# A change to a kernel

A Trainium2 kernel in Tile for eight cores. Each change is traced through the code before it is run; then its result is given, and at the end why.

## The inputs

From the reference program:

~~~python
kernel_name = 'mk_perceiver_d1_seqx_r2_32679e'
~~~

The reference program's inputs, by name, type and shape, before any split over the cores:

~~~text
x: bfloat16 [8, 128, 512]
ctx_1024: bfloat16 [8, 2048, 512]
L0_xattn_wq: bfloat16 [512, 512]
L0_xattn_bq: bfloat16 [512]
L0_xattn_wk: bfloat16 [512, 512]
L0_xattn_bk: bfloat16 [512]
L0_xattn_wv: bfloat16 [512, 512]
L0_xattn_bv: bfloat16 [512]
L0_xattn_wo: bfloat16 [512, 512]
L0_xattn_bo: bfloat16 [512]
L0_attn_Wq: bfloat16 [1024, 512]
L0_attn_Wk: bfloat16 [1024, 512]
L0_attn_Wv: bfloat16 [1024, 512]
L0_attn_Wo: bfloat16 [512, 1024]
L0_attn_lq1: bfloat16 [16, 32]
L0_attn_lk1: bfloat16 [16, 32]
L0_attn_lq2: bfloat16 [16, 32]
L0_attn_lk2: bfloat16 [16, 32]
L0_attn_rms_scale: bfloat16 [64]
L0_ffn_gate_w: bfloat16 [512, 8]
L0_ffn_gate_b: bfloat16 [8]
L0_ffn_expert_w: bfloat16 [8, 512, 512]
L0_ffn_expert_b: bfloat16 [8, 512]
~~~

## The kernel

This version passes the check below.

~~~python
from concourse import mybir
import concourse.bass as bass
from concourse.masks import make_identity
FP = mybir.dt.float32
BF = mybir.dt.bfloat16
AF = mybir.ActivationFunctionType
ALU = mybir.AluOpType
AX = mybir.AxisListType
ET = mybir.EngineType
CORES = ("core_a", "core_b", "hbm")
def input_shard_spec():
    return {"x": (CORES, None, None), "ctx_1024": (CORES, None, None)}
def kernel(tc, ins, outs):
    nc = tc.nc
    with tc.tile_pool(name="sb", bufs=1) as sb, tc.tile_pool(name="rot", bufs=2) as rot, \
            tc.tile_pool(name="ps", bufs=1, space=bass.MemoryType.PSUM) as ps:
        with tc.manual_schedule(engines={ET.PE, ET.DVE, ET.Activation, ET.Pool}):
            fin = compute(tc, nc, ins, sb, rot, ps)
        every = sb.tile([128, 2, 8, 256], BF, name="every", tag="PT2")
        with tc.collective(replica_groups=[list(range(8))], shared_outs=[every[:]], sems=2) as cc:
            for i in range(2):
                cc.remote_dma_broadcast_einops(every[:, i], fin[i][:], remote_sem=cc.sems[i], repeat="R p f -> S p R f")
            for i in range(2):
                cc.wait_inc(cc.sems[i], 16, acquire=[every[:, i]])
                nc.sync.dma_start(out=outs[0][:, :, i * 256:(i + 1) * 256].rearrange("r p f -> p r f"), in_=every[:, i])
def compute(tc, nc, ins, sb, rot, ps):
    x_d = ins["x"][0]
    ctx_d = ins["ctx_1024"][0]
    D, NCH = 512, 4
    SC = 32.0 ** -0.5
    V_, A_, G_, mm = nc.vector, nc.scalar, nc.gpsimd, nc.tensor.matmul
    def wtile(shape=(128, 512), dt=FP):
        return ps.tile(list(shape), dt, name="w", tag="w", bufs=2)
    def stile(shape=(128, 512), dt=FP):
        return ps.tile(list(shape), dt, name="s", tag="s", bufs=5)
    def otile(shape=(128, 512), dt=FP):
        return ps.tile(list(shape), dt, name="o", tag="o", bufs=1)
    def hslice(i):
        return slice(i * 256, (i + 1) * 256)
    def load_T(name, src, pieces=1):
        rows, cols = src.shape
        t = sb.tile([128, cols // 128, rows], BF, name=name, tag=name)
        r = rows // pieces
        for i in range(pieces):
            nc.sync.dma_start_transpose(out=t[:, :, i * r:(i + 1) * r], in_=src[i * r:(i + 1) * r, :])
        return t
    zz = sb.tile([128, 512], BF, name="zz")
    V_.memset(zz[:], 0.0)
    x_sb = sb.tile([128, D], BF, name="x_sb")
    A_.dma_start(out=x_sb[:], in_=x_d)
    A_.preload_act_table_set("natural_log_exp_and_others")
    bqk = sb.tile([128, 2, 4], BF, name="bqk")
    wk_d = ins["L0_xattn_wk"]
    wkT = sb.tile([128, 4, 512], BF, name="wkT")
    nc.sync.dma_start_transpose(out=wkT[:, :, 0:256], in_=wk_d[0:256, :])
    cT = [load_T("cT0", ctx_d[0:512, :])]
    with nc.allow_non_contiguous_dma(reason="small bias"):
        nc.sync.dma_start(out=bqk[:, 1], in_=ins["L0_xattn_bk"].rearrange("(m p) -> p m", p=128))
        nc.sync.dma_start_transpose(out=wkT[:, :, 256:512], in_=wk_d[256:512, :])
        wvT = load_T("wvT", ins["L0_xattn_wv"][:, :])
        wqT = load_T("wqT", ins["L0_xattn_wq"][:, :])
        nc.sync.dma_start(out=bqk[:, 0], in_=ins["L0_xattn_bq"].rearrange("(m p) -> p m", p=128))
    for c in range(1, NCH):
        cT.append(load_T(f"cT{c}", ctx_d[c * 512:(c + 1) * 512, :]))
    woT = load_T("woT", ins["L0_xattn_wo"][:, :])
    aqT = load_T("aqT", ins["L0_attn_Wq"][:, :])
    akT = load_T("akT", ins["L0_attn_Wk"][:, :])
    avT = load_T("avT", ins["L0_attn_Wv"][:, :])
    aoT = load_T("aoT", ins["L0_attn_Wo"][:, :])
    ident = sb.tile([128, 128], BF, name="ident")
    make_identity(nc, ident[:])
    V = [sb.tile([128, 16, 33], BF, name=f"V{i}") for i in range(16)]
    for i in range(16):
        G_.memset(V[i][:, :, 32:33], 1.0)
    maskn = sb.tile([128, 4, 128], BF, name="maskn")
    G_.memset(maskn[:], 0.0)
    G_.affine_select(out=maskn[:], in_=maskn[:], pattern=[[0, 4], [1, 128]], compare_op=ALU.is_ge,
                     fill=-30000.0, base=0, channel_multiplier=-1)
    maskf = maskn[:].rearrange("p a b -> p (a b)")
    bo_r = sb.tile([1, D], BF, name="bo_r")
    G_.dma_start(out=bo_r[:], in_=ins["L0_xattn_bo"].rearrange("(o d) -> o d", o=1))
    bv_bc = sb.tile([128, D], BF, name="bv_bc")
    G_.dma_start(out=bv_bc[:], in_=ins["L0_xattn_bv"].rearrange("(o d) -> o d", o=1).broadcast_to([128, D]))
    lq = []
    for n in ("lq1", "lk1", "lq2", "lk2"):
        t = sb.tile([1, 16, 32], BF, name=n)
        G_.dma_start(out=t[:], in_=ins["L0_attn_" + n].rearrange("(o h) d -> o h d", o=1))
        lq.append(t)
    identn = sb.tile([128, 128], BF, name="identn")
    G_.tensor_scalar(identn[:], ident[:], -1.0, None, op0=ALU.mult)
    gb_r = sb.tile([1, 8], BF, name="gb_r")
    G_.dma_start(out=gb_r[:], in_=ins["L0_ffn_gate_b"].rearrange("(o d) -> o d", o=1))
    gw = sb.tile([128, 4, 8], BF, name="gw")
    G_.dma_start(out=gw[:], in_=ins["L0_ffn_gate_w"].rearrange("(k p) e -> p k e", p=128))
    eb = sb.tile([8, D], BF, name="eb")
    G_.dma_start(out=eb[:], in_=ins["L0_ffn_expert_b"][:, :])
    rs = sb.tile([128, 1], BF, name="rs")
    for i in range(2):
        G_.dma_start(out=rs[i * 64:(i + 1) * 64], in_=ins["L0_attn_rms_scale"].rearrange("(p o) -> p o", o=1))
    pr = []
    for a, b in ((0, 1), (2, 3)):
        t = rot.tile([1, 16, 32], FP, name="pr", tag="t2")
        G_.tensor_tensor(out=t[:], in0=lq[a][:], in1=lq[b][:], op=ALU.mult)
        pr.append(t)
    eps = sb.tile([128, 1], FP, name="eps")
    V_.memset(eps[:], 1e-5)
    ones1 = sb.tile([1, 128], FP, name="ones1")
    V_.memset(ones1[:], 1.0)
    ones1b = sb.tile([1, 128], BF, name="ones1b")
    V_.memset(ones1b[:], 1.0)
    onec = sb.tile([128, 1], BF, name="onec")
    V_.memset(onec[:], 1.0)
    def warm(s, n):
        for _ in range(n):
            mm(s[:], lhsT=zz[:, 0:128], rhs=zz[:], start=True, stop=False, skip_group_check=True)
    def fill_mask(s):
        mm(s[:], lhsT=ident[:], rhs=maskf, start=True, stop=False, skip_group_check=True)
    def ln_stats(parts, name):
        st = sb.tile([128, len(parts), 6], FP, name=name + "st")
        mv = sb.tile([128, 2], FP, name=name + "mv")
        rstd = sb.tile([128, 1], FP, name=name + "rs")
        for i, p in enumerate(parts):
            V_.bn_stats(out=st[:, i], in_=p)
        V_.bn_aggr(out=mv[:], in_=st[:])
        A_.activation(rstd[:], mv[:, 1:2], AF.Ln, bias=eps[:], scale=1.0)
        A_.activation(rstd[:], rstd[:], AF.Exp, scale=-0.5)
        return mv, rstd
    def ln_apply_T(parts, mv, rstd, name):
        h = sb.tile([128, 512], BF, name=name + "h", tag="lnh")
        hT = sb.tile([128, 4, 128], BF, name=name + "hT", tag="lnhT")
        xc = sb.tile([128, 256], FP, name=name + "xc", tag="lnxc")
        nmr = sb.tile([128, 1], FP, name=name + "nmr")
        V_.tensor_scalar(xc[:], parts[0], mv[:, 0:1], None, op0=ALU.subtract)
        V_.scalar_tensor_tensor(out=nmr[:], in0=mv[:, 0:1], scalar=-1.0, in1=rstd[:], op0=ALU.mult, op1=ALU.mult)
        V_.tensor_scalar(h[:, hslice(0)], xc[:], rstd[:], None, op0=ALU.mult)
        A_.activation(h[:, hslice(1)], parts[1], AF.Identity, bias=nmr[:], scale=rstd[:])
        for i in range(2):
            p = (otile, stile)[i]((128, 2, 128), BF)
            for k in range(2):
                kk = i * 2 + k
                nc.tensor.transpose(p[:, k], h[:, kk * 128:(kk + 1) * 128], ident[:])
            V_.tensor_copy(hT[:, 2 * i:2 * i + 2], p[:])
        return hT
    warm(stile(), 9)
    qT = sb.tile([128, 4, 128], BF, name="qT")
    KT = [[sb.tile([128, 512], BF, name=f"KT{c}_{m}") for m in range(4)] for c in range(NCH)]
    PTc = [sb.tile([128, 16, 4, 128], BF, name=f"PT{c}", tag=f"PT{c}") for c in range(NCH)]
    bqkf = sb.tile([128, 2, 4], FP, name="bqkf")
    def K_mm(g):
        c, m = divmod(g, 4)
        kp = stile() if g < 2 else wtile()
        for k in range(4):
            mm(kp[:], lhsT=wkT[:, k, m * 128:(m + 1) * 128], rhs=cT[c][:, k], start=(k == 0), stop=(k == 3))
        return kp
    def K_unit(g, kp=None):
        c, m = divmod(g, 4)
        kp = kp or K_mm(g)
        if g < 4:
            A_.activation(KT[c][m][:], kp[:], AF.Identity, bias=bqkf[:, 1, m:m + 1])
        else:
            V_.tensor_scalar(KT[c][m][:], kp[:], bqkf[:, 1, m:m + 1], None, op0=ALU.add)
    def V_unit(kt):
        c, t = divmod(kt, 4)
        vp = wtile()
        for k in range(4):
            mm(vp[:], lhsT=cT[c][:, k, t * 128:(t + 1) * 128], rhs=wvT[:, k], start=(k == 0), stop=(k == 3))
        V_.tensor_tensor(out=V[kt][:, :, 0:32], in0=vp[:].rearrange("p (h d) -> p h d", d=32),
                         in1=bv_bc[:].rearrange("p (h d) -> p h d", d=32), op=ALU.add)
    def S_batch(g):
        c, m = divmod(g, 4)
        s = [stile() for _ in range(4)]
        for t in range(4):
            for j in range(4):
                r = slice(32 * j, 32 * j + 32)
                mm(s[j][:, t * 128:(t + 1) * 128], lhsT=KT[c][m][r, t * 128:(t + 1) * 128],
                   rhs=qT[r, m], start=True, stop=True)
        for j in range(4):
            A_.activation(PTc[c][:, m * 4 + j], s[j][:].rearrange("p (a b) -> p a b", b=128), AF.Exp, scale=SC)
    O = [None, None]
    okf = sb.tile([128, 64], BF, name="okf")
    okv = sb.tile([128, 64], FP, name="okv")
    okc = sb.tile([128, 64], FP, name="okc")
    rl = okv[:, 0:16].unsqueeze(2)
    def clamp(a, b):
        G_.tensor_scalar(okc[:, a:b], okv[:, a:b], 2.0 ** -60, 2.0 ** 60, op0=ALU.max, op1=ALU.min)
    def PV_unit(kt, g=0, heads=range(8)):
        c, t = divmod(kt, 4)
        if O[g] is None:
            O[g] = (otile, stile)[g]()
        for hh in heads:
            h = g * 8 + hh
            mm(O[g][:, hh * 33:(hh + 1) * 33], lhsT=PTc[c][:, h, t], rhs=V[kt][:, h],
               start=(kt == 0 and hh == 0), stop=(kt == 15), skip_group_check=True)
    mv, rstd = ln_stats([x_sb[:]], "ln1")
    kp01 = [K_mm(0), K_mm(1)]
    h1T = ln_apply_T([x_sb[:, hslice(0)], x_sb[:, hslice(1)]], mv, rstd, "ln1")
    V_.tensor_copy(bqkf[:, 1], bqk[:, 1])
    K_unit(0, kp01[0])
    K_unit(1, kp01[1])
    K_unit(2)
    K_unit(3)
    V_unit(0)
    V_.tensor_copy(bqkf[:, 0], bqk[:, 0])
    qp = stile((128, 4, 128))
    for m in range(4):
        for k in range(4):
            mm(qp[:, m], lhsT=wqT[:, k, m * 128:(m + 1) * 128], rhs=h1T[:, k], start=(k == 0), stop=(k == 3))
    V_.tensor_tensor(out=qT[:], in0=qp[:], in1=bqkf[:, 0].unsqueeze(2).broadcast_to([128, 4, 128]), op=ALU.add)
    V_unit(1)
    plan = ["V2 V3", "K4 V4", "K5 V5", "K6 V6", "K7 V7", "K8 V8", "K9 P0 P1 P2", "K10 V9", "K11 V10", "K12 V11",
            "K13 P3 P4 P5", "K14 V12", "K15 V13", "V14 P6 P7 P8", "V15 P9 P10 P11", ""]
    for g in range(16):
        S_batch(g)
        for u in plan[g].split():
            {"K": K_unit, "V": V_unit, "P": PV_unit}[u[0]](int(u[1:]))
        if g == 6:
            sm = [sb.tile([1, 16], FP, name=f"sm{i}") for i in range(2)]
            ex = [sb.tile([1, 16], FP, name=f"ex{i}") for i in range(2)]
            V_.reduce_sum(out=sm[0][:], in_=pr[0][:], axis=AX.X)
        if g == 7:
            V_.reduce_sum(out=sm[1][:], in_=pr[1][:], axis=AX.X)
        if g == 9:
            for i in range(2):
                A_.activation(ex[i][:], sm[i][:], AF.Exp)
        if g == 10:
            rsf = sb.tile([128, 1], FP, name="rsf")
            V_.tensor_scalar(rsf[:], rs[:], 1.0 - 0.8, None, op0=ALU.mult)
            lam1 = sb.tile([1, 2, 16], FP, name="lam1")
            V_.scalar_tensor_tensor(out=lam1[:, 0], in0=ex[0][:], scalar=0.8, in1=ex[1][:], op0=ALU.add, op1=ALU.subtract)
            V_.scalar_tensor_tensor(out=lam1[:, 1], in0=lam1[:, 0], scalar=-1.0, in1=lam1[:, 0], op0=ALU.mult, op1=ALU.max)
            V_.tensor_scalar(lam1[:, 1], lam1[:, 1], 1.0, None, op0=ALU.add)
            V_.reciprocal(lam1[:, 1], lam1[:, 1])
    ewt = [sb.tile([128, 4, 4, 512], BF, name=f"ew{i}", tag=f"PT{i}") for i in range(2)]
    ew = [ewt[e // 4][:, e % 4] for e in range(8)]
    for e in range(8):
        nc.sync.dma_start(out=ew[e], in_=ins["L0_ffn_expert_w"][e].rearrange("(k p) d -> p k d", p=128))
    co = sb.tile([128, 16, 32], BF, name="co")
    cof = co[:].rearrange("p h d -> p (h d)")
    coT = sb.tile([128, 4, 128], BF, name="coT")
    xw = [wtile((128, 256)) for _ in range(2)]
    def resid(i):
        mm(xw[i][:], lhsT=ident[:], rhs=x_sb[:, hslice(i)], start=True, stop=False, skip_group_check=True)
        mm(xw[i][:], lhsT=ones1b[:], rhs=bo_r[:, hslice(i)], start=False, stop=False, skip_group_check=True)
    def norm(g):
        og = O[g][:, 0:264].rearrange("p (h d) -> p h d", d=33)
        hs = slice(g * 8, g * 8 + 8)
        V_.reciprocal(rl[:, hs], og[:, :, 32:33])
        V_.tensor_tensor(out=co[:, hs], in0=og[:, :, 0:32], in1=rl[:, hs].broadcast_to([128, 8, 32]), op=ALU.mult)
    def tr(g):
        p = otile((128, 2, 128), BF)
        for k in range(2):
            kk = g * 2 + k
            nc.tensor.transpose(p[:, k], cof[:, kk * 128:(kk + 1) * 128], ident[:])
        V_.tensor_copy(coT[:, 2 * g:2 * g + 2], p[:])
    def wo(hg, i):
        mm(xw[i][:], lhsT=coT[:, hg], rhs=woT[:, hg, hslice(i)], start=False, stop=(hg == 3), skip_group_check=True)
    for kt in range(8):
        PV_unit(kt, 1)
    for kt in range(12, 16):
        PV_unit(kt, 0)
    norm(0)
    for kt in range(8, 12):
        PV_unit(kt, 1)
    for kt in range(12, 16):
        PV_unit(kt, 1, range(4))
    tr(0)
    for kt in range(12, 16):
        PV_unit(kt, 1, range(4, 8))
    norm(1)
    clamp(0, 16)
    resid(0)
    resid(1)
    lam2 = sb.tile([128, 2, 16], FP, name="lam2")
    lps = stile((128, 2, 16))
    mm(lps[:], lhsT=ones1[:], rhs=lam1[:], start=True, stop=True)
    A_.activation(lam2[:], lps[:], AF.Copy)
    lam, la = lam2[:, 0], lam2[:, 1]
    tr(1)
    S2 = [stile() for _ in range(4)]
    for i in range(2):
        wo(0, i)
        wo(1, i)
    for i in range(2):
        wo(2, i)
        wo(3, i)
    xwa = [p[:] for p in xw]
    mv, rstd = ln_stats(xwa, "ln2")
    for j in (0, 1, 2, 3, 0, 1, 2, 3):
        fill_mask(S2[j])
    h2T = ln_apply_T(xwa, mv, rstd, "ln2")
    x1h = sb.tile([128, D], BF, name="x1h")
    x1l = sb.tile([128, D], BF, name="x1l")
    for i in range(2):
        A_.activation(x1h[:, hslice(i)], xw[i][:], AF.Copy)
        V_.tensor_tensor(out=x1l[:, hslice(i)], in0=xw[i][:], in1=x1h[:, hslice(i)], op=ALU.subtract)
    aq = sb.tile([128, 8, 128], BF, name="aq")
    ak = sb.tile([128, 8, 128], BF, name="ak")
    V2 = sb.tile([128, 1024], BF, name="V2")
    P2 = sb.tile([128, 8, 4, 128], BF, name="P2", tag="PT3")
    def qk_unit(half, dst, w, pt, eng):
        p = pt((128, 4, 128))
        for kh in range(2):
            for mi in range(4):
                m = half * 4 + mi
                for k in range(2 * kh, 2 * kh + 2):
                    mm(p[:, mi], lhsT=w[:, k, m * 128:(m + 1) * 128], rhs=h2T[:, k],
                       start=(k == 0 and mi == 0), stop=(k == 3), skip_group_check=True)
        if eng is A_:
            A_.activation(dst[:, half * 4:half * 4 + 4], p[:], AF.Copy)
        else:
            V_.tensor_copy(dst[:, half * 4:half * 4 + 4], p[:])
    def v_unit(half, pt):
        p = pt()
        for k in range(4):
            mm(p[:], lhsT=h2T[:, k], rhs=avT[:, k, half * 512:(half + 1) * 512], start=(k == 0), stop=(k == 3))
        V_.tensor_tensor(out=V2[:, half * 512:(half + 1) * 512].rearrange("p (h d) -> p h d", d=64),
                         in0=p[:].rearrange("p (h d) -> p h d", d=64),
                         in1=la[:, half * 8:half * 8 + 8].unsqueeze(2).broadcast_to([128, 8, 64]), op=ALU.mult)
    def s2_unit(half, S):
        for mi in range(4):
            for j in range(4):
                r = slice(32 * j, 32 * j + 32)
                m = half * 4 + mi
                mm(S[j][:, mi * 128:(mi + 1) * 128], lhsT=ak[r, m], rhs=aq[r, m], start=False, stop=(mi == 3), skip_group_check=True)
        for j in (1, 3, 0, 2):
            A_.activation(P2[:, half * 4 + j], S[j][:].rearrange("p (a b) -> p a b", b=128), AF.Exp, scale=SC)
    oc = sb.tile([128, 16, 64], BF, name="oc")
    ocf = oc[:].rearrange("p h d -> p (h d)")
    ocT = sb.tile([128, 8, 128], BF, name="ocT")
    yw = None
    post = [None, None]
    def pv2(half):
        hs = slice(half * 8, half * 8 + 8)
        Lp = [wtile((128, 8)) for _ in range(2)]
        Oh = [(otile if half == 0 and i == 0 else stile)() for i in range(2)]
        r2 = sb.tile([128, 8], FP, name=f"r2{half}")
        l1s = sb.tile([128, 8], FP, name=f"l1s{half}")
        t2 = rot.tile([128, 512], BF, name="t2", tag="t2b")
        for comp in (1, 0):
            for j in (comp, comp + 2):
                for mi in range(4):
                    hl = 2 * mi + j // 2
                    mm(Lp[comp][:, hl:hl + 1], lhsT=P2[:, half * 4 + j, mi], rhs=onec[:],
                       start=(j < 2 and mi == 0), stop=True, skip_group_check=True)
            if comp == 1:
                ks = slice(16 + half * 16, 24 + half * 16)
                V_.reciprocal(okv[:, ks], Lp[1][:])
                V_.tensor_tensor(out=r2[:], in0=okv[:, ks], in1=lam[:, hs], op=ALU.mult)
            else:
                V_.tensor_tensor(out=r2[:], in0=r2[:], in1=Lp[0][:], op=ALU.mult)
                A_.activation(okv[:, half * 16 + 24:half * 16 + 32], Lp[0][:], AF.Copy)
                V_.tensor_tensor(out=l1s[:], in0=Lp[0][:], in1=la[:, hs], op=ALU.mult)
                G_.tensor_tensor(out=l1s[:], in0=l1s[:], in1=l1s[:], op=ALU.mult)
                clamp(16 + half * 16, 32 + half * 16)
            for j in (comp, comp + 2):
                for mi in range(4):
                    hl = 2 * mi + j // 2
                    h = half * 8 + hl
                    mm(Oh[comp][:, hl * 64:(hl + 1) * 64], lhsT=P2[:, half * 4 + j, mi], rhs=V2[:, h * 64:(h + 1) * 64],
                       start=(j < 2 and mi == 0), stop=(comp == 1), skip_group_check=True)
        V_.tensor_tensor(out=t2[:].rearrange("p (h d) -> p h d", d=64), in0=Oh[1][:].rearrange("p (h d) -> p h d", d=64),
                         in1=r2[:].unsqueeze(2).broadcast_to([128, 8, 64]), op=ALU.mult)
        sq = rot.tile([128, 8, 64], BF, name="sq", tag="sq")
        post[half] = (Oh[0], t2, sq, l1s)
    def sub2(half):
        o, t2, sq, l1s = post[half]
        mm(o[:], lhsT=identn[:], rhs=t2[:], start=False, stop=True, skip_group_check=True)
        A_.activation(sq[:], o[:].rearrange("p (h d) -> p h d", d=64), AF.Square)
    def rms2(half):
        o, t2, sq, l1s = post[half]
        ss = okv[:, 48 + half * 8:56 + half * 8]
        V_.reduce_sum(out=ss, in_=sq[:], axis=AX.X)
        V_.scalar_tensor_tensor(out=ss, in0=l1s[:], scalar=64e-5, in1=ss, op0=ALU.mult, op1=ALU.add)
        rr = sb.tile([128, 8], FP, name=f"rr{half}")
        A_.activation(rr[:], ss, AF.Ln, scale=1.0 / 64)
        A_.activation(rr[:], rr[:], AF.Exp, scale=-0.5)
        clamp(48 + half * 8, 56 + half * 8)
        return rr
    def oc2(half, rr):
        o = post[half][0]
        V_.tensor_tensor(out=oc[:, half * 8:half * 8 + 8], in0=o[:].rearrange("p (h d) -> p h d", d=64),
                         in1=rr[:].unsqueeze(2).broadcast_to([128, 8, 64]), op=ALU.mult)
    def tr2(half):
        p = stile((128, 4, 128), BF)
        for k in range(4):
            kk = half * 4 + k
            nc.tensor.transpose(p[:, k], ocf[:, kk * 128:(kk + 1) * 128], ident[:])
        A_.activation(ocT[:, half * 4:half * 4 + 2], p[:, 0:2], AF.Copy, scale=rsf[:])
        V_.tensor_scalar(ocT[:, half * 4 + 2:half * 4 + 4], p[:, 2:4], rsf[:], None, op0=ALU.mult)
    qk_unit(0, aq, aqT, otile, A_)
    qk_unit(0, ak, akT, stile, V_)
    qk_unit(1, aq, aqT, wtile, V_)
    s2_unit(0, S2)
    qk_unit(1, ak, akT, wtile, V_)
    v_unit(0, otile)
    S3 = [stile() for _ in range(4)]
    for j in (1, 3, 0, 2):
        fill_mask(S3[j])
    s2_unit(1, S3)
    pv2(0)
    v_unit(1, stile)
    pv2(1)
    x2w = [wtile((128, 256)) for _ in range(2)]
    yw = stile()
    sub2(0)
    for i in range(2):
        mm(x2w[i][:], lhsT=ident[:], rhs=x1h[:, hslice(i)], start=True, stop=False, skip_group_check=True)
        mm(x2w[i][:], lhsT=ident[:], rhs=x1l[:, hslice(i)], start=False, stop=False, skip_group_check=True)
    sub2(1)
    rr0 = rms2(0)
    rr1 = rms2(1)
    V_.tensor_tensor(out=okf[:], in0=okv[:], in1=okc[:], op=ALU.is_equal)
    flag = sb.tile([1, 1], mybir.dt.int32, name="flag")
    fp = otile((1, 64))
    mm(fp[:], lhsT=onec[:], rhs=okf[:], start=True, stop=True)
    oc2(0, rr0)
    oc2(1, rr1)
    fs = sb.tile([1, 64], FP, name="fs")
    fa = sb.tile([1, 1], FP, name="fa")
    A_.activation(fs[:], fp[:], AF.Copy, accum_out=fa[:])
    A_.activation(flag[:], fa[:], AF.Copy)
    warm(yw, 8)
    tr2(0)
    tr2(1)
    for i in range(2):
        for k in range(4):
            mm(x2w[i][:], lhsT=ocT[:, k], rhs=aoT[:, k, hslice(i)], start=False, stop=False, skip_group_check=True)
    for i in range(2):
        for k in range(4, 8):
            mm(x2w[i][:], lhsT=ocT[:, k], rhs=aoT[:, k, hslice(i)], start=False, stop=(k == 7), skip_group_check=True)
    rv = nc.values_load(flag[:], engines=[ET.PE, ET.DVE, ET.Activation], min_val=0, max_val=8192)
    with tc.If(rv < 8192):
        mm(x2w[0][:, 0:128], lhsT=ident[:], rhs=ident[:], start=True, stop=True, skip_group_check=True)
        A_.activation(oc[:, 0], x2w[0][:, 0:64], AF.Copy)
        V_.tensor_copy(h2T[:, 0], oc[:, 0:2])
    x2a = [p[:] for p in x2w]
    mv, rstd = ln_stats(x2a, "ln3")
    warm(yw, 6)
    h3T = ln_apply_T(x2a, mv, rstd, "ln3")
    gp = stile((128, 8))
    mm(gp[:], lhsT=ones1b[:], rhs=gb_r[:], start=True, stop=False, skip_group_check=True)
    for k in range(4):
        mm(gp[:], lhsT=h3T[:, k], rhs=gw[:, k], start=False, stop=(k == 3), skip_group_check=True)
    gm = sb.tile([128, 1], FP, name="gm")
    V_.reduce_max(out=gm[:], in_=gp[:], axis=AX.X, negate=True)
    ge = sb.tile([128, 8], FP, name="ge")
    gs = sb.tile([128, 1], FP, name="gs")
    A_.activation(ge[:], gp[:], AF.Exp, bias=gm[:], accum_out=gs[:])
    V_.tensor_scalar(gs[:], gs[:], 0.1, None, op0=ALU.mult)
    wsel = sb.tile([128, 8], FP, name="wsel")
    ws = sb.tile([128, 1], FP, name="ws")
    V_.scalar_tensor_tensor(out=wsel[:], in0=ge[:], scalar=gs[:], in1=ge[:], op0=ALU.is_ge, op1=ALU.mult, accum_out=ws[:])
    wz = sb.tile([128, 1], FP, name="wz")
    V_.scalar_tensor_tensor(out=wz[:], in0=ws[:], scalar=0.0, in1=ws[:], op0=ALU.is_equal, op1=ALU.add)
    V_.reciprocal(wz[:], wz[:])
    wb = sb.tile([128, 8], BF, name="wb")
    V_.tensor_scalar(wb[:], wsel[:], wz[:], None, op0=ALU.mult)
    V_.tensor_scalar(wsel[:], wsel[:], wz[:], None, op0=ALU.mult)
    wT = sb.tile([8, 128], BF, name="wT")
    fin = [sb.tile([128, 256], BF, name=f"fin{i}") for i in range(2)]
    ys = []
    def ffn_mm(n):
        i, e = divmod(n, 8)
        y = (otile if n in (7, 13) else stile)((128, 256))
        for k in range(4):
            mm(y[:], lhsT=h3T[:, k], rhs=ew[e][:, k, hslice(i)], start=(k == 0), stop=(k == 3))
        ys.append(y)
    for n in range(5):
        ffn_mm(n)
    wTp = otile((8, 128), BF)
    nc.tensor.transpose(wTp[:], wb[:], ident[:])
    base = sb.tile([128, 2, 256], FP, name="base", tag="cT1")
    ffn_mm(5)
    tmps = [sb.tile([128, 4, 256], FP, name=f"tmp{i}", tag=f"cT{2 + i}") for i in range(2)]
    used = {"z": 0, "pacc": 0, "accA": 0, "accB": 0}
    def ptile(tag):
        k = list(used).index(tag)
        used[tag] += 1
        return tmps[k // 2][:, k % 2 * 2 + used[tag] % 2]
    z0, z3 = ptile("z"), ptile("z")
    A_.activation(z0, ys[0][:], AF.Copy, scale=wsel[:, 0:1])
    A_.activation(wT[:], wTp[:], AF.Copy)
    A_.activation(z3, ys[3][:], AF.Copy, scale=wsel[:, 3:4])
    P0 = ptile("pacc")
    G_.tensor_tensor(out=P0, in0=z0, in1=z3, op=ALU.add)
    for i in range(2):
        mm(x2w[i][:], lhsT=wT[:], rhs=eb[:, hslice(i)], start=False, stop=True, skip_group_check=True)
        A_.activation(base[:, i], x2w[i][:], AF.Copy)
    P1 = ptile("pacc")
    G_.tensor_tensor(out=P1, in0=P0, in1=base[:, 0], op=ALU.add)
    for i in range(2):
        A = B = C = None
        P = base[:, 1] if i else P1
        for e in range(8):
            n = i * 8 + e
            w = wsel[:, e:e + 1]
            y = ys[n][:]
            if e in (0, 3):
                if i == 1:
                    z = ptile("z")
                    A_.activation(z, y, AF.Copy, scale=w)
                    p2 = ptile("pacc")
                    G_.tensor_tensor(out=p2, in0=z, in1=P, op=ALU.add)
                    P = p2
            elif e in (1, 2):
                t = ptile("acc" + "AB"[e - 1])
                V_.tensor_scalar(t, y, w, None, op0=ALU.mult)
                A, B = (t, B) if e == 1 else (A, t)
            elif e == 4:
                t = ptile("accB")
                V_.scalar_tensor_tensor(out=t, in0=y, scalar=w, in1=B, op0=ALU.mult, op1=ALU.add)
                B = t
            else:
                t = ptile("accA" if e != 6 else "accB")
                V_.scalar_tensor_tensor(out=t, in0=y, scalar=w, in1=A if e != 6 else B, op0=ALU.mult, op1=ALU.add)
                if e == 6:
                    B = t
                else:
                    A = t
                if e == (7, 5)[i]:
                    t = ptile("accB")
                    V_.tensor_tensor(out=t, in0=B, in1=P, op=ALU.add)
                    B = t
            if n + 6 < 16:
                ffn_mm(n + 6)
        V_.tensor_tensor(out=fin[i][:], in0=A, in1=B, op=ALU.add)
    return fin
~~~

## The check

Each version is built for the chip and then run in the instruction-level simulator with its race detector on. The run must end, and the outputs must be finite and agree with the reference within bounds. A version can fail by a data race, a semaphore race, a deadlock, NaN or inf, wrong values, a read of memory that it has not written, or a refusal by the build. The simulator fills memory that was never written with NaN and refuses most reads of bytes that still belong to an earlier tile. Tile gives a tile its slot at its first write; tiles of one tag take their slots in the order in which the code first writes them, while other ready work may be reordered; a deadlock over slots is found when the kernel is built.

## Change 1, to the kernel above

~~~diff
--- before.py
+++ after.py
@@ -75,7 +75,7 @@
     maskn = sb.tile([128, 4, 128], BF, name="maskn")
     G_.memset(maskn[:], 0.0)
     G_.affine_select(out=maskn[:], in_=maskn[:], pattern=[[0, 4], [1, 128]], compare_op=ALU.is_ge,
-                     fill=-30000.0, base=0, channel_multiplier=-1)
+                     fill=-1e30, base=0, channel_multiplier=-1)
     maskf = maskn[:].rearrange("p a b -> p (a b)")
     bo_r = sb.tile([1, D], BF, name="bo_r")
     G_.dma_start(out=bo_r[:], in_=ins["L0_xattn_bo"].rearrange("(o d) -> o d", o=1))
@@ -295,24 +295,24 @@
         V_.tensor_tensor(out=x1l[:, hslice(i)], in0=xw[i][:], in1=x1h[:, hslice(i)], op=ALU.subtract)
     aq = sb.tile([128, 8, 128], BF, name="aq")
     ak = sb.tile([128, 8, 128], BF, name="ak")
-    V2 = sb.tile([128, 1024], BF, name="V2")
+    V2 = sb.tile([128, 1024], BF, name="Vs")
     P2 = sb.tile([128, 8, 4, 128], BF, name="P2", tag="PT3")
-    def qk_unit(half, dst, w, pt, eng):
+    def qk_unit(half, dst, w, pt, eng, hT):
         p = pt((128, 4, 128))
         for kh in range(2):
             for mi in range(4):
                 m = half * 4 + mi
                 for k in range(2 * kh, 2 * kh + 2):
-                    mm(p[:, mi], lhsT=w[:, k, m * 128:(m + 1) * 128], rhs=h2T[:, k],
+                    mm(p[:, mi], lhsT=w[:, k, m * 128:(m + 1) * 128], rhs=hT[:, k],
                        start=(k == 0 and mi == 0), stop=(k == 3), skip_group_check=True)
         if eng is A_:
             A_.activation(dst[:, half * 4:half * 4 + 4], p[:], AF.Copy)
         else:
             V_.tensor_copy(dst[:, half * 4:half * 4 + 4], p[:])
-    def v_unit(half, pt):
+    def v_unit(half, pt, hT):
         p = pt()
         for k in range(4):
-            mm(p[:], lhsT=h2T[:, k], rhs=avT[:, k, half * 512:(half + 1) * 512], start=(k == 0), stop=(k == 3))
+            mm(p[:], lhsT=hT[:, k], rhs=avT[:, k, half * 512:(half + 1) * 512], start=(k == 0), stop=(k == 3))
         V_.tensor_tensor(out=V2[:, half * 512:(half + 1) * 512].rearrange("p (h d) -> p h d", d=64),
                          in0=p[:].rearrange("p (h d) -> p h d", d=64),
                          in1=la[:, half * 8:half * 8 + 8].unsqueeze(2).broadcast_to([128, 8, 64]), op=ALU.mult)
@@ -387,55 +387,134 @@
             nc.tensor.transpose(p[:, k], ocf[:, kk * 128:(kk + 1) * 128], ident[:])
         A_.activation(ocT[:, half * 4:half * 4 + 2], p[:, 0:2], AF.Copy, scale=rsf[:])
         V_.tensor_scalar(ocT[:, half * 4 + 2:half * 4 + 4], p[:, 2:4], rsf[:], None, op0=ALU.mult)
-    qk_unit(0, aq, aqT, otile, A_)
-    qk_unit(0, ak, akT, stile, V_)
-    qk_unit(1, aq, aqT, wtile, V_)
+    def softmax_rows(parts, Pm, l, name):
+        n = len(parts)
+        mx = rot.tile([128, 4], FP, name=name + "mx", tag="emx")
+        nb = rot.tile([128, 1], FP, name=name + "nb", tag="enb")
+        for c in range(n):
+            V_.reduce_max(out=mx[:, c:c + 1], in_=parts[c], axis=AX.X)
+        V_.reduce_max(out=nb[:], in_=mx[:, 0:n], axis=AX.X)
+        V_.tensor_scalar(nb[:], nb[:], -SC, None, op0=ALU.mult)
+        for c in range(n):
+            A_.activation(Pm[c], parts[c], AF.Exp, scale=SC, bias=nb[:], accum_out=l[:, c:c + 1])
+    def exact():
+        scr = sb.tile([128, 2, 16, 128], BF, name="scr", tag="PT3")
+        Pm, Pt = scr[:, 0], scr[:, 1]
+        lx = sb.tile([128, 4], FP, name="lx")
+        rx = sb.tile([128, 3], FP, name="rx")
+        for h in range(16):
+            m, j = divmod(h, 4)
+            r = slice(32 * j, 32 * j + 32)
+            s = [stile() for _ in range(4)]
+            for c in range(4):
+                mm(s[c][:], lhsT=qT[r, m], rhs=KT[c][m][r], start=True, stop=True)
+            softmax_rows([t[:] for t in s], [Pm[:, 4 * c:4 * c + 4].rearrange("p a b -> p (a b)") for c in range(4)], lx, f"ex{h}")
+            for c in range(4):
+                p = stile((128, 4, 128), BF)
+                for t in range(4):
+                    nc.tensor.transpose(p[:, t], Pm[:, 4 * c + t], ident[:])
+                V_.tensor_copy(Pt[:, 4 * c:4 * c + 4], p[:])
+            o = otile((128, 33))
+            for kt in range(16):
+                mm(o[:], lhsT=Pt[:, kt], rhs=V[kt][:, h], start=(kt == 0), stop=(kt == 15))
+            V_.reciprocal(rx[:, 0:1], o[:, 32:33])
+            V_.tensor_scalar(co[:, h], o[:, 0:32], rx[:, 0:1], None, op0=ALU.mult)
+        for g in range(2):
+            tr(g)
+        x1a = [p[:] for p in x2w]
+        for i in range(2):
+            mm(x1a[i], lhsT=ident[:], rhs=x_sb[:, hslice(i)], start=True, stop=False, skip_group_check=True)
+            mm(x1a[i], lhsT=ones1b[:], rhs=bo_r[:, hslice(i)], start=False, stop=False, skip_group_check=True)
+            for k in range(4):
+                mm(x1a[i], lhsT=coT[:, k], rhs=woT[:, k, hslice(i)], start=False, stop=(k == 3), skip_group_check=True)
+        mv, rstd = ln_stats(x1a, "ln2e")
+        hT = ln_apply_T(x1a, mv, rstd, "ln2e")
+        for i in range(2):
+            A_.activation(x1h[:, hslice(i)], x1a[i], AF.Copy)
+            V_.tensor_tensor(out=x1l[:, hslice(i)], in0=x1a[i], in1=x1h[:, hslice(i)], op=ALU.subtract)
+        for half in range(2):
+            qk_unit(half, aq, aqT, stile, V_, hT)
+            qk_unit(half, ak, akT, stile, V_, hT)
+            v_unit(half, stile, hT)
+        la2 = sb.tile([128, 16], FP, name="la2")
+        V_.scalar_tensor_tensor(out=la2[:], in0=la, scalar=64e-5, in1=la, op0=ALU.mult, op1=ALU.mult)
+        of = sb.tile([128, 2, 64], FP, name="of")
+        for h in range(16):
+            for comp in range(2):
+                m, j = divmod(2 * h + comp, 4)
+                r = slice(32 * j, 32 * j + 32)
+                s = stile((128, 128))
+                mm(s[:], lhsT=maskn[:, 0], rhs=ident[:], start=True, stop=False, skip_group_check=True)
+                mm(s[:], lhsT=aq[r, m], rhs=ak[r, m], start=False, stop=True, skip_group_check=True)
+                softmax_rows([s[:]], [Pm[:, comp]], lx, f"es{h}{comp}")
+                V_.reciprocal(rx[:, comp:comp + 1], lx[:, 0:1])
+                p = stile((128, 128), BF)
+                nc.tensor.transpose(p[:], Pm[:, comp], ident[:])
+                V_.tensor_copy(Pt[:, comp], p[:])
+                o = otile((128, 64))
+                mm(o[:], lhsT=Pt[:, comp], rhs=V2[:, h * 64:(h + 1) * 64], start=True, stop=True)
+                V_.tensor_scalar(of[:, comp], o[:], rx[:, comp:comp + 1], None, op0=ALU.mult)
+            V_.tensor_scalar(of[:, 1], of[:, 1], lam[:, h:h + 1], None, op0=ALU.mult)
+            V_.tensor_tensor(out=of[:, 0], in0=of[:, 0], in1=of[:, 1], op=ALU.subtract)
+            V_.tensor_tensor(out=of[:, 1], in0=of[:, 0], in1=of[:, 0], op=ALU.mult)
+            V_.reduce_sum(out=rx[:, 2:3], in_=of[:, 1], axis=AX.X)
+            V_.tensor_tensor(out=rx[:, 2:3], in0=rx[:, 2:3], in1=la2[:, h:h + 1], op=ALU.add)
+            A_.activation(rx[:, 2:3], rx[:, 2:3], AF.Ln, scale=1.0 / 64)
+            A_.activation(rx[:, 2:3], rx[:, 2:3], AF.Exp, scale=-0.5)
+            V_.tensor_scalar(oc[:, h], of[:, 0], rx[:, 2:3], None, op0=ALU.mult)
+        x1_to_x2()
+        for half in range(2):
+            tr2(half)
+        wo2()
+    def x1_to_x2():
+        for i in range(2):
+            mm(x2w[i][:], lhsT=ident[:], rhs=x1h[:, hslice(i)], start=True, stop=False, skip_group_check=True)
+            mm(x2w[i][:], lhsT=ident[:], rhs=x1l[:, hslice(i)], start=False, stop=False, skip_group_check=True)
+    def wo2():
+        for half in range(2):
+            for i in range(2):
+                for k in range(half * 4, half * 4 + 4):
+                    mm(x2w[i][:], lhsT=ocT[:, k], rhs=aoT[:, k, hslice(i)], start=False, stop=(k == 7), skip_group_check=True)
+    qk_unit(0, aq, aqT, otile, A_, h2T)
+    qk_unit(0, ak, akT, stile, V_, h2T)
+    qk_unit(1, aq, aqT, wtile, V_, h2T)
     s2_unit(0, S2)
-    qk_unit(1, ak, akT, wtile, V_)
-    v_unit(0, otile)
+    qk_unit(1, ak, akT, wtile, V_, h2T)
+    v_unit(0, otile, h2T)
     S3 = [stile() for _ in range(4)]
     for j in (1, 3, 0, 2):
         fill_mask(S3[j])
     s2_unit(1, S3)
     pv2(0)
-    v_unit(1, stile)
+    v_unit(1, stile, h2T)
     pv2(1)
     x2w = [wtile((128, 256)) for _ in range(2)]
     yw = stile()
     sub2(0)
-    for i in range(2):
-        mm(x2w[i][:], lhsT=ident[:], rhs=x1h[:, hslice(i)], start=True, stop=False, skip_group_check=True)
-        mm(x2w[i][:], lhsT=ident[:], rhs=x1l[:, hslice(i)], start=False, stop=False, skip_group_check=True)
+    x1_to_x2()
     sub2(1)
     rr0 = rms2(0)
     rr1 = rms2(1)
+    oc2(0, rr0)
+    oc2(1, rr1)
+    warm(yw, 8)
     V_.tensor_tensor(out=okf[:], in0=okv[:], in1=okc[:], op=ALU.is_equal)
+    tr2(0)
+    tr2(1)
     flag = sb.tile([1, 1], mybir.dt.int32, name="flag")
+    fs = sb.tile([1, 64], FP, name="fs")
+    fa = sb.tile([1, 1], FP, name="fa")
     fp = otile((1, 64))
     mm(fp[:], lhsT=onec[:], rhs=okf[:], start=True, stop=True)
-    oc2(0, rr0)
-    oc2(1, rr1)
-    fs = sb.tile([1, 64], FP, name="fs")
-    fa = sb.tile([1, 1], FP, name="fa")
     A_.activation(fs[:], fp[:], AF.Copy, accum_out=fa[:])
     A_.activation(flag[:], fa[:], AF.Copy)
-    warm(yw, 8)
-    tr2(0)
-    tr2(1)
-    for i in range(2):
-        for k in range(4):
-            mm(x2w[i][:], lhsT=ocT[:, k], rhs=aoT[:, k, hslice(i)], start=False, stop=False, skip_group_check=True)
-    for i in range(2):
-        for k in range(4, 8):
-            mm(x2w[i][:], lhsT=ocT[:, k], rhs=aoT[:, k, hslice(i)], start=False, stop=(k == 7), skip_group_check=True)
+    wo2()
     rv = nc.values_load(flag[:], engines=[ET.PE, ET.DVE, ET.Activation], min_val=0, max_val=8192)
     with tc.If(rv < 8192):
-        mm(x2w[0][:, 0:128], lhsT=ident[:], rhs=ident[:], start=True, stop=True, skip_group_check=True)
-        A_.activation(oc[:, 0], x2w[0][:, 0:64], AF.Copy)
-        V_.tensor_copy(h2T[:, 0], oc[:, 0:2])
+        exact()
     x2a = [p[:] for p in x2w]
     mv, rstd = ln_stats(x2a, "ln3")
-    warm(yw, 6)
+    warm(stile(), 6)
     h3T = ln_apply_T(x2a, mv, rstd, "ln3")
     gp = stile((128, 8))
     mm(gp[:], lhsT=ones1b[:], rhs=gb_r[:], start=True, stop=False, skip_group_check=True)
~~~

### Trace

1. Hunks in order.
 - `maskn` fill becomes `-1e30` (SBUF, bf16).
 - The [128,1024] tile is renamed from "V2" to "Vs".
 - `qk_unit` and `v_unit` take `hT` in place of the captured `h2T`.
 - `softmax_rows` is added, with rot tags `emx` and `enb`.
 - `exact` is added, with `scr` on tag PT3, new `lx`, `rx`, `la2`, `of`, and PSUM tags s and o plus `x2w`.
 - `x1_to_x2` and `wo2` hold the moved loops.
 - `oc2`, `warm(yw, 8)` and `tr2` move ahead of `fp`. `okf` is now computed after `oc2`.
 - The If body becomes `exact()`.
 - The warm-up after the If uses a fresh `stile()` instead of `yw`.

2. Mask fill. Can -1e30 give inf or NaN on the normal path? bf16 holds it. `fill_mask` multiplies by `ident`: each output is one -1e30 plus products 0 * -1e30 = -0. Filling `S2` twice does not add, since both fills have `start=True`. The score adds onto -1e30, then Exp with scale 0.177 sees about -1.8e29 and gives 0, as -5303 did. The diagonal is unmasked, so row sums stay positive. Closed: the same zeros result.

3. Rename. `V` tiles are named `V{i}`, so `V[2]` carried the name "V2". If the name serves as the tag, the old [128,1024] tile reused the slot of `V[2]`. `exact` reads `V[kt][:, h]` for kt = 0..15, kt = 2 included. With "Vs" nothing claims the bytes of `V[2]`, so that late read meets its own data.

4. Other inputs of `exact`. `qT`, `KT`, `x_sb`, `bo_r`, `woT`, `aqT`, `akT`, `avT`, `aoT` and `lam2` have names no later tile takes. Of the PT tags, PT0 and PT1 (`ewt`) and PT3 (`P2`) are reused before the If. None holds an input of `exact`. `scr` is 2*16*128*2 = 8192 bytes in a 16384-byte slot, and `P2` is last read by `pv2(1)`.

5. The `lnhT` slot has one buffer. Inside, `ln_apply_T(..., "ln2e")` makes a new `hT`. Is `h2T` still needed? Its last access is now `v_unit(1, stile, h2T)` before the If, because the old write `V_.tensor_copy(h2T[:, 0], ...)` is gone. `h3T` follows after `hT` is read by both halves. `lnh` and `lnxc` go the same way, so no cycle arises.

6. PSUM slots: w 2, s 5, o 1, eight banks. `x2w` holds both w slots, and `exact` calls no `wtile`. Before the If, `Oh` tiles end at `t2` or `oc2`, the `tr2` tiles at their copies, `yw` at `warm(yw, 8)`, and `fp` at `fs`. Had `yw` lived across the If, four s slots would remain; it does not.
 Head 0: `s[0..3]` take four slots and p for c=0 the fifth; p for c=1 needs `s[0]`, freed by its maximum and Exp. Head 8: s tiles wait for copied p tiles. Head 15 is the same, then `tr(0)` takes o after `co[:, 15]`. PE waits for ACT, ACT for DVE maxima, and those for earlier matmuls and other earlier work. No circle.

7. Moved flag. `fp` is an o tile whose predecessor is `Oh[0]` of half 0, read by `sub2(0)` and `oc2(0)`, both now earlier. `okf` reads `okv` and `okc`; the last writers are `rms2(1)` and its Pool `clamp`. DVE waits there, and Pool waits only on `okv`. `onec` sums 128*64 = 8192, as `rv < 8192` expects.

8. `wo2`: half 0 runs i = 0, 1 with k = 0..3, half 1 runs k = 4..7, stop at k = 7. This matches the removed loops. `x1_to_x2` still precedes `sub2(1)`. Both helpers are bound before `exact()` is called, and `x2w` is too.

9. Engines in the If. `values_load` covers PE, DVE and Activation. `exact` issues matmuls, transposes, `V_` and `A_` work only; `clamp`, the Pool user, is not called. No DMA is inside.

10. Legality. `x1l` takes one PSUM input and one SBUF input, within the Trainium skill's PSUM page limit of one PSUM tensor input on VectorE. Transposes write bf16 from bf16. `Pm` pieces are [128,512] against [128,512] PSUM; `Pt[:, kt]` is [128,128], `V[kt][:, h]` is [128,33], o is [128,33]. Scalars from `rx`, `lam` and `nb` are fp32 [128,1]. `maskn[:, 0]` with `ident` gives its transpose, matching [query, key] scores. The 32-row matmul into s follows a 128-row one sharing its rows, as in `s2_unit`. A one-shot `accum_out` into `lx[:, c:c+1]` has the form already used for `fa`.

11. Arithmetic of the branch. h=5 gives m=1, j=1, matching `m * 4 + j`. For stage two, h=5, comp=1: divmod(11,4) = (2,3), and `pv2` has hl = 2*2+1 = 5. With V scaled by `la`, the epsilon 64e-5*la^2 over 64 is consistent. `x2w` restarts with `start=True` and is rebuilt before ln3.

12. Later `start=False` into `x2w` from `wT`: both paths leave every column written, so it accumulates. The new `stile()` for six warm matmuls is written with `start=True` and never read.

13. Space. Large tiles: weights and contexts 61440, V 16896, KT 16384, PT 65536, and the rest, come to about 204500 bytes with "Vs"; small tiles padded to 32 add about 1900. The branch adds `of` 512, `la2` 64, `lx` and `rx` 64, ln2e 160, rot 128: 928. About 207300 against about 208 KiB (the skill's SBUF page: 224 KiB less 16 KiB scratch). It fits by about 5.6 KB.

14. Weighing. No fault was found on either path, and the main path computes what it did. The riskiest access is the late read of `V[2]` with the slot reuse of `lnhT`; `name="Vs"` and the `hT` argument close these. What remains is how a long If body fares in the build. The forecast is a pass.

Verdict before the run: it passes the check (chance of passing: 83 in 100).

### Result

The version passed the check.

## Why change 1 passed

A near version deadlocked:

~~~text
concourse.bass_interp.DeadlockException: Deadlock detected!
Tile s_1548 (needed by I-1544, BassTileConditionalBlock from kernel.py::513) is waiting for a slot of tag 's' (without tag= or offset=, a tile's tag is its name) of pool 'ps' (bufs=5); only 1 of that tag's slots is held (by s_1463), but this control-flow block can't start until as many are free as its body uses.
If the tiles on a line above must be live at the same time, raise bufs= for their tag or give some of them another tag.
Core 0, ins I-3368, InstBNStats from kernel.py::123 deadlocked waiting for instruction I-3360, InstMatmult from kernel.py::477 to complete in instruction I-3368
[cut]
~~~

From that version to this one:

~~~diff
--- before.py
+++ after.py
@@ -515,5 +515,5 @@
     x2a = [p[:] for p in x2w]
     mv, rstd = ln_stats(x2a, "ln3")
-    warm(yw, 6)
+    warm(stile(), 6)
     h3T = ln_apply_T(x2a, mv, rstd, "ln3")
     gp = stile((128, 8))
~~~

The easiest place to break is tag `s`, with `bufs=5`, at the entry of `with tc.If(rv < 8192): exact()`. The message gives the rule: the control-flow block cannot start until as many slots of a tag are free as its body uses, those already held by tiles used in its body (here `x2w` on tag `w`) aside. The body calls `stile()` for four score tiles and then for transposes, so it can take all five. The message prints no number, but it counts one of five slots held and still refuses the entry, so the body uses all five.

In the near version `warm(yw, 6)` stands after the If. The tile `yw` then stays live across it. It is the one holder, `s_1463`: the only line that differs takes the use of `yw` after the If away, and that version passes. Four slots are free, the block waits for the fifth, and the matmuls that would release `yw` come behind the block. The message's "only 1 of that tag's slots is held" fits this.

Here the line reads `warm(stile(), 6)`, so the last use of `yw` is `warm(yw, 8)`, before the If. The other earlier `s` tiles end there too: `Oh` at `t2` or `oc2`, the `tr2` tiles at their copies. The `o` slot is released when `fs` reads `fp`, and the body opens no `w` tile.

The kernel before the change also kept `yw` across its If, but that short body opened no PSUM tile and so needed no slot.

This deadlock was found at build, so it gives no program for a chip.

The trace in hindsight. The forecast was right. Step 6 decided it: "Had `yw` lived across the If, four s slots would remain; it does not." It lacked the rule that the block waits at entry for all its body uses; it followed the slots tile by tile inside the body, and step 14 put the main risk elsewhere.

Step 13 is false in "weights and contexts 61440": four 4096-byte weights, four 4096-byte contexts and four 8192-byte attention weights make 65536.

The message confirms step 3's condition that a tile without `tag=` or `offset=` is tagged by its name. The pass settles the space doubt and step 14's doubt about building the long If body.

To carry over. When an If body grows to open pool tiles, list per tag every tile first written before the If, not used in its body and still used after it, and check that the remaining slots are as many as the body uses, since the block waits for them at entry, even where the body could run tile by tile with fewer.
